# A change to a kernel

A Trainium2 kernel in Tile for eight cores. Each change is traced through the code before it is run; then its result is given, and at the end why.

## The inputs

From the reference program:

~~~python
kernel_name = 'mk_rec_standalone_d1_rec_r8_9c35a6'
_drawn_inputs = setup_float32
def setup_float32(seed: int=0):
    np.random.seed(seed)
    _w = jnp.asarray
    def _rec_inputs():
        import jax
        import jax.numpy as jnp
        _rk = jax.random.key(0)
        r_goods = -6.35064e-05 + 0.99983 * jax.random.normal(jax.random.fold_in(_rk, 1), (2048, 200, 32), jnp.float32)
        r_candidate_ad = -0.00499425 + 1.0058 * jax.random.normal(jax.random.fold_in(_rk, 2), (2048, 32), jnp.float32)
        return (r_goods, r_candidate_ad)
    r_goods, r_candidate_ad = _rec_inputs()
    def _L0_rec_setup():
        import jax, jax.numpy as jnp
        import numpy as np
        B, N, K = (1024, 200, 32)
        HID = 36
        IN_DIM = K * (K + 2)
        key = jax.random.key(0)
        ks = jax.random.split(key, 4)
        candidate_ad = jax.random.normal(ks[0], (B, K), dtype=jnp.float32)
        goods = jax.random.normal(ks[1], (B, N, K), dtype=jnp.float32)
        W1 = jax.random.normal(ks[2], (IN_DIM, HID), dtype=jnp.float32) * (1.0 / np.sqrt(IN_DIM))
        b1 = jnp.zeros((HID,), dtype=jnp.float32)
        W2 = jax.random.normal(ks[3], (HID, 1), dtype=jnp.float32) * (1.0 / np.sqrt(HID))
        b2 = jnp.zeros((1,), dtype=jnp.float32)
        return {'candidate_ad': candidate_ad, 'goods': goods, 'W1': W1, 'b1': b1, 'W2': W2, 'b2': b2}
    _L0_rec_all = _L0_rec_setup()
    _L0_rec_in = {k: v for k, v in _L0_rec_all.items() if k in ('W1', 'b1', 'W2', 'b2')}
    del _L0_rec_all
    return {'r_goods': r_goods, 'r_candidate_ad': r_candidate_ad, 'L0_rec_W1': _L0_rec_in['W1'], 'L0_rec_b1': _L0_rec_in['b1'], 'L0_rec_W2': _L0_rec_in['W2'], 'L0_rec_b2': _L0_rec_in['b2']}
def setup_float32(seed=0):
    import zlib
    import numpy as np
    out = dict(_drawn_inputs(seed))
    spreads = {'L0_rec_b1': (0.0, 0.352)}
    factors = {}
    for name, (base, spread) in spreads.items():
        noise = np.random.default_rng([zlib.crc32(name.encode()), seed]).standard_normal(out[name].shape)
        drawn = base * np.exp(spread * noise) if base else spread * noise
        out[name] = jnp.asarray(drawn.astype(out[name].dtype))
    for name, factor in factors.items():
        out[name] = (out[name] * factor).astype(out[name].dtype)
    return out
def setup_inputs():
    return {k: jnp.asarray(v).astype(jnp.bfloat16) for k, v in setup_float32(0).items()}
~~~

## The kernel

This version passes the check below.

~~~python
from concourse import mybir
import concourse.bass as bass
BF = mybir.dt.bfloat16
F32 = mybir.dt.float32
ACTF = mybir.ActivationFunctionType
ALU = mybir.AluOpType
ONES2 = 1.0019378662109375
def input_shard_spec():
    a = ("core_a", "core_b", "hbm")
    return {"r_goods": (a, None, None), "r_candidate_ad": (a, None)}
NT = 22
P0 = 6
BATCHES = [(0, 5), (5, 10), (10, 15), (15, 19), (19, 22)]
LGROUPS = [(0, 1), (1, 3), (3, 6), (6, 10), (10, 14), (14, 18), (18, 22)]
def kernel(tc, ins, outs):
    nc = tc.nc
    goods = ins["r_goods"]
    ad = ins["r_candidate_ad"]
    W1, b1, W2, b2 = (ins["L0_rec_" + s] for s in ("W1", "b1", "W2", "b2"))
    out = outs[0]
    def dram(ap, off, dims):
        return bass.AP(tensor=ap.tensor, offset=ap.offset + off, ap=dims)
    gf = goods[:, :, :]
    with tc.sbuf_pool(name="sb", bufs=1) as sb, \
            tc.psum_pool(name="ps", bufs=1) as ps, tc.psum_pool(name="pp", bufs=3) as pp:
        L = sb.tile([96, NT, 800], BF, name="L")
        L25 = sb.tile([100, 66, 256], BF, name="L25")
        G = [sb.tile([97, 800], BF, name=f"G{i}") for i in range(6)]
        BD = sb.tile([97, 88, 108], BF, name="BD")
        Dsb = sb.tile([96, 88, 36], BF, name="Dsb")
        Waug = sb.tile([33, 1152], BF, name="Waug")
        Whj = sb.tile([33, 36, 32], BF, name="Whj")
        Wk = sb.tile([33, 36], BF, name="Wk")
        adl = sb.tile([32, 256], BF, name="adl")
        adT = sb.tile([33, 264], BF, name="adT")
        bsb = sb.tile([22, 432], BF, name="bsb")
        W2BD = sb.tile([108, 3], BF, name="W2BD")
        b2b = sb.tile([100, 1], BF, name="b2b")
        b2f = sb.tile([100, 1], F32, name="b2f")
        A = [sb.tile([108, 828], BF, name=f"A{i}") for i in range(3)]
        mask1 = sb.tile([100, 4], BF, name="mask1")
        SI = sb.tile([128, 4, 32], BF, name="SI")
        w_sb = sb.tile([100, 66, 8], BF, name="w_sb")
        Wm = sb.tile([100, 66, 8, 4], BF, name="Wm")
        Y = sb.tile([128, 4, 264], BF, name="Y")
        R = sb.tile([128, 64], BF, name="R")
        every = sb.tile([128, 8, 64], BF, name="every")
        dum = sb.tile([1, 1], F32, name="dum")
        wps = ps.tile([128, 512], F32, name="wps")
        ops = ps.tile([128, 512], F32, name="ops")
        def load_L(t0, t1, eng):
            if t0 == 0:
                eng.dma_start(out=L[64:96, 0, :], in_=dram(gf, 0, [[800, 32], [1, 800]]))
            else:
                eng.dma_start(out=L[:, t0:t1, :], in_=dram(gf, (12 * t0 - 8) * 6400, [[800, 96], [76800, t1 - t0], [1, 800]]))
        def load_L25(c0, c1, eng):
            c0 = max(c0, 2)
            eng.dma_start(out=L25[:, c0:c1, :], in_=dram(gf, (4 * c0 - 8) * 6400, [[256, 100], [25600, c1 - c0], [1, 256]]))
        w1f = W1[:, :]
        with tc.manual_schedule():
            nc.sync.dma_start(out=adl[:].rearrange("p (a i) -> p a i", a=8), in_=ad.rearrange("(a p) i -> p a i", p=32))
            nc.scalar.dma_start(out=Waug[0:32, :], in_=dram(w1f, 64 * 36, [[1152, 32], [1, 1152]]))
            nc.scalar.dma_start(out=Waug[32:33, :], in_=dram(w1f, 32 * 36, [[1152, 1], [1, 1152]]))
            nc.sync.dma_start(out=Wk[0:32, :], in_=W1[0:32, :])
            nc.sync.dma_start(out=Wk[32:33, :], in_=b1.rearrange("(o h) -> o h", o=1))
            for (t0, t1) in LGROUPS[:3]:
                load_L(t0, t1, nc.sync)
            nc.gpsimd.memset(dum[:], 0.0)
            nc.gpsimd.memset(adT[0:32, 0:8], 0.0)
            nc.gpsimd.memset(adT[32:33, :].bitcast(F32), ONES2)
            nc.gpsimd.memset(W2BD[:], 0.0)
            for q in range(3):
                nc.gpsimd.dma_start(out=W2BD[36 * q:36 * q + 36, q:q + 1], in_=W2[:, :])
            nc.gpsimd.dma_start(out=b2b[:], in_=dram(b2[:], 0, [[0, 100], [1, 1]]))
            nc.scalar.activation(dum[:], dum[:], ACTF.Sigmoid)
            nc.vector.memset(BD[0:96, 0:4 * P0, :].bitcast(F32), 0.0)
            for i in range(6):
                nc.vector.memset(G[i][96:97, :].bitcast(F32), ONES2)
            nc.vector.memset(G[0][0:64, :].bitcast(F32), 0.0)
            nc.gpsimd.memset(BD[0:96, 4 * P0:, :].bitcast(F32), 0.0)
            for i in range(3):
                nc.gpsimd.memset(A[i][:, 800:828], 0.0)
            nc.gpsimd.memset(mask1[:], 1.0)
            nc.gpsimd.affine_select(out=mask1[:], in_=mask1[:], pattern=[[-25, 4]], compare_op=ALU.is_ge, fill=0.0, base=0, channel_multiplier=1)
            nc.gpsimd.affine_select(out=mask1[:], in_=mask1[:], pattern=[[25, 4]], compare_op=ALU.is_ge, fill=0.0, base=24, channel_multiplier=-1)
            nc.gpsimd.memset(SI[:], 0.0)
            nc.gpsimd.affine_select(out=SI[:], in_=SI[:], pattern=[[-32, 4], [-1, 32]], compare_op=ALU.not_equal, fill=1.0, base=0, channel_multiplier=1)
            nc.gpsimd.tensor_copy(b2f[:], b2b[:])
            nc.vector.transpose(adT[0:32, 8:264], adl[:])
            wj = Waug[:].rearrange("p (j h) -> p h j", h=36)
            nc.scalar.activation(Whj[:, 0:18, :], wj[:, 0:18, :], ACTF.Identity)
            nc.vector.tensor_copy(Whj[:, 18:36, :], wj[:, 18:36, :])
            adk = adT[:].rearrange("p (t c) -> p c t", c=12)
            for k in range(4):
                for q in range(3):
                    c = 36 * (3 * k + q)
                    nc.tensor.matmul(wps[0:22, c:c + 36], adk[:, 4 * q + k, :], Wk[:], start=True, stop=True)
            nc.scalar.activation(bsb[:], wps[0:22, 0:432], ACTF.Identity)
            nc.scalar.dma_start(out=BD[96:97, :, :].rearrange("p (t k) c -> p t (k c)", k=4), in_=bsb[:])
            adq = adT[:].rearrange("p (t q k) -> p q t k", q=3, k=4)
            def d_mm(dst, hs, t0, t1):
                n = 4 * (t1 - t0)
                for i, h in enumerate(hs):
                    for q in range(3):
                        nc.tensor.matmul(dst(i, n)[32 * q:32 * q + 32, :], Whj[:, h, :], adq[:, q, t0:t1, :], start=True, stop=True)
            Dv = Dsb[:].rearrange("p g h -> p h g")
            def diag(t0, t1, engs):
                for q in range(3):
                    engs[q].tensor_copy(BD[32 * q:32 * q + 32, 4 * t0:4 * t1, 36 * q:36 * q + 36].bitcast(F32),
                                        Dsb[32 * q:32 * q + 32, 4 * t0:4 * t1, :].bitcast(F32))
            def newP():
                return pp.tile([128, 4, 256], F32, name="P")
            P = newP()
            Pf = P[:].rearrange("p (a b) c -> p a (b c)", a=2)
            n0 = 4 * P0
            d_mm(lambda i, n: Pf[:, i // 18, (i % 18) * n0:(i % 18) * n0 + n0], range(36), 0, P0)
            nc.scalar.activation(Dv[:, 0:18, 0:n0], Pf[0:96, 0, 0:18 * n0].rearrange("p (h g) -> p h g", g=n0), ACTF.Identity)
            nc.vector.tensor_copy(Dv[:, 18:36, 0:n0], Pf[0:96, 1, 0:18 * n0].rearrange("p (h g) -> p h g", g=n0))
            def d_chunk(h0, h1):
                P = newP()
                Pf = P[:].rearrange("p (a b) c -> p a (b c)", a=2)
                d_mm(lambda i, n: Pf[:, i // 8, (i % 8) * 64:(i % 8) * 64 + 64], range(h0, h1), P0, NT)
                for a in range((h1 - h0 + 7) // 8):
                    m = min(8, h1 - h0 - 8 * a)
                    nc.scalar.activation(Dv[:, h0 + 8 * a:h0 + 8 * a + m, n0:], Pf[0:96, a, 0:64 * m].rearrange("p (h g) -> p h g", g=64), ACTF.Identity)
            def tr(T):
                g = G[T % 6]
                if T == 0:
                    nc.vector.transpose(g[64:96, :], L[64:96, 0, :])
                else:
                    nc.vector.transpose(g[0:96, :], L[:, T, :])
            def mm1(T):
                P = newP()
                g = G[T % 6][:].rearrange("p (nn k ng) -> p k ng nn", k=4, ng=8)
                for k in range(4):
                    nc.tensor.matmul(P[0:108, k, 0:200], BD[:, 4 * T + k, :], g[:, k], start=True, stop=True)
                a = A[T % 3]
                nc.scalar.activation(a[:, 0:800].rearrange("p (nn k n) -> p k nn n", nn=8, k=4),
                                     P[0:108, :, 0:200].rearrange("p k (n nn) -> p k nn n", nn=8), ACTF.Sigmoid)
            def mm2(T, bi):
                t0, _ = BATCHES[bi]
                a = A[T % 3]
                base = (bi % 2) * 256 + (T - t0) * 24
                wv = wps[:, base:base + 24].rearrange("p (q nn) -> p nn q", nn=8)
                for nn in range(8):
                    nc.tensor.matmul(wv[:, nn, :], a[:, nn * 100:nn * 100 + 128], W2BD[:], start=True, stop=True)
            def evac_w(bi):
                t0, t1 = BATCHES[bi]
                n = 24 * (t1 - t0)
                c0, c1 = 3 * t0, 3 * t1
                base = (bi % 2) * 256
                nc.scalar.activation(w_sb[:, c0:c1, :], wps[0:100, base:base + n].rearrange("p (c n) -> p c n", n=8), ACTF.Identity, bias=b2f[:, 0:1])
                m = 8 * (c1 - c0)
                nc.gpsimd.tensor_tensor(out=Wm[:, c0:c1].rearrange("p c n k -> p (c n) k"),
                                        in0=w_sb[:, c0:c1, :].rearrange("p c n -> p (c n)").unsqueeze(2).to_broadcast([100, m, 4]),
                                        in1=mask1[:].unsqueeze(1).to_broadcast([100, m, 4]), op=ALU.mult)
            def mm3(bi):
                t0, t1 = BATCHES[bi]
                c0, c1 = 3 * t0, 3 * t1
                base = (bi % 2) * 256
                for c in range(max(c0, 2), c1):
                    o = ops[:, base + 16 * (c - c0):base + 16 * (c - c0) + 16]
                    for hf in range(2):
                        nc.tensor.matmul(o, L25[:, c, 128 * hf:128 * hf + 128],
                                         Wm[:, c, 4 * hf:4 * hf + 4, :].rearrange("p n k -> p (n k)"), start=(hf == 0), stop=(hf == 1))
                a0 = max(c0, 2)
                nc.vector.tensor_copy(Y[:, :, 4 * a0:4 * c1].rearrange("p n (c k) -> p c n k", k=4),
                                      ops[:, base + 16 * (a0 - c0):base + 16 * (c1 - c0)].rearrange("p (c n k) -> p c n k", n=4, k=4))
            diag(0, P0, [nc.vector, nc.vector, nc.vector])
            tr(0)
            tr(1)
            late = [(LGROUPS[3], BATCHES[0]), (LGROUPS[4], BATCHES[1]), (LGROUPS[5], BATCHES[2]), (LGROUPS[6], BATCHES[3])]
            for (a, b) in late:
                load_L(a[0], a[1], nc.sync)
                load_L25(3 * b[0], 3 * b[1], nc.sync)
            load_L25(3 * BATCHES[4][0], 3 * BATCHES[4][1], nc.sync)
            end_of = {b[1] - 1: i for i, b in enumerate(BATCHES)}
            batch_of = {t: i for i, b in enumerate(BATCHES) for t in range(*b)}
            pend = None
            for s in range(NT):
                if s + 2 < NT:
                    tr(s + 2)
                mm1(s)
                if s == 0:
                    d_chunk(0, 16)
                if s == 1:
                    d_chunk(16, 32)
                if s == 2:
                    d_chunk(32, 36)
                    diag(P0, NT, [nc.gpsimd] * 3)
                if s >= 1:
                    mm2(s - 1, batch_of[s - 1])
                    if pend is not None:
                        mm3(pend)
                        pend = None
                    if s - 1 in end_of:
                        pend = end_of[s - 1]
                        evac_w(pend)
            mm2(NT - 1, batch_of[NT - 1])
            if pend is not None:
                mm3(pend)
            evac_w(4)
            mm3(4)
            Yv = Y[:, :, 8:264].rearrange("p n (b t) -> p n t b", t=2)
            for hf in range(2):
                for n in range(4):
                    nc.tensor.matmul(wps[:, 256 + 32 * hf:256 + 32 * hf + 32], Yv[:, n, hf, :], SI[:, n, :], start=(n == 0), stop=(n == 3))
            nc.vector.tensor_copy(R[:], wps[:, 256:320])
        with tc.collective(replica_groups=[list(range(8))], shared_outs=[every[:]], sems=1) as cc:
            (recv,) = cc.sems
            cc.remote_dma_broadcast_einops(every[:], R[:], remote_sem=recv, repeat="R p f -> S p R f")
            cc.wait_inc(recv, 16, acquire=[every[:]])
        nc.sync.dma_start(out=out[:, :].flatten().rearrange("(r p f) -> p r f", r=8, p=128), in_=every[:])
~~~

## The check

Each version is built for the chip and then run in the instruction-level simulator with its race detector on. The run must end, and the outputs must be finite and agree with the reference within bounds. A version can fail by a data race, a semaphore race, a deadlock, NaN or inf, wrong values, a read of memory that it has not written, or a refusal by the build. The simulator fills memory that was never written with NaN and refuses most reads of bytes that still belong to an earlier tile. Tile gives a tile its slot at its first write; tiles of one tag take their slots in the order in which the code first writes them, while other ready work may be reordered; a deadlock over slots is found when the kernel is built.

## Change 1, to the kernel above

~~~diff
--- before.py
+++ after.py
@@ -9,9 +9,10 @@
     a = ("core_a", "core_b", "hbm")
     return {"r_goods": (a, None, None), "r_candidate_ad": (a, None)}
 NT = 22
-P0 = 6
-BATCHES = [(0, 5), (5, 10), (10, 15), (15, 19), (19, 22)]
-LGROUPS = [(0, 1), (1, 3), (3, 6), (6, 10), (10, 14), (14, 18), (18, 22)]
+NG = 8
+NA = 4
+DG = 4
+BATCHES = [(0, 5), (5, 10), (10, 15), (15, 20), (20, 22)]
 def kernel(tc, ins, outs):
     nc = tc.nc
     goods = ins["r_goods"]
@@ -25,19 +26,20 @@
             tc.psum_pool(name="ps", bufs=1) as ps, tc.psum_pool(name="pp", bufs=3) as pp:
         L = sb.tile([96, NT, 800], BF, name="L")
         L25 = sb.tile([100, 66, 256], BF, name="L25")
-        G = [sb.tile([97, 800], BF, name=f"G{i}") for i in range(6)]
-        BD = sb.tile([97, 88, 108], BF, name="BD")
+        G = [sb.tile([97, 800], BF, name=f"G{i}") for i in range(NG)]
+        BD = sb.tile([97, 88, 128], BF, name="BD")
         Dsb = sb.tile([96, 88, 36], BF, name="Dsb")
         Waug = sb.tile([33, 1152], BF, name="Waug")
         Whj = sb.tile([33, 36, 32], BF, name="Whj")
         Wk = sb.tile([33, 36], BF, name="Wk")
         adl = sb.tile([32, 256], BF, name="adl")
         adT = sb.tile([33, 264], BF, name="adT")
-        bsb = sb.tile([22, 432], BF, name="bsb")
+        bsb = sb.tile([22, 4, 108], BF, name="bsb")
+        w2c = sb.tile([108, 1], BF, name="w2c")
         W2BD = sb.tile([108, 3], BF, name="W2BD")
         b2b = sb.tile([100, 1], BF, name="b2b")
         b2f = sb.tile([100, 1], F32, name="b2f")
-        A = [sb.tile([108, 828], BF, name=f"A{i}") for i in range(3)]
+        A = [sb.tile([108, 828], BF, name=f"A{i}") for i in range(NA)]
         mask1 = sb.tile([100, 4], BF, name="mask1")
         SI = sb.tile([128, 4, 32], BF, name="SI")
         w_sb = sb.tile([100, 66, 8], BF, name="w_sb")
@@ -48,112 +50,107 @@
         dum = sb.tile([1, 1], F32, name="dum")
         wps = ps.tile([128, 512], F32, name="wps")
         ops = ps.tile([128, 512], F32, name="ops")
-        def load_L(t0, t1, eng):
+        def load_L(t0, t1):
             if t0 == 0:
-                eng.dma_start(out=L[64:96, 0, :], in_=dram(gf, 0, [[800, 32], [1, 800]]))
+                nc.sync.dma_start(out=L[64:96, 0, :], in_=dram(gf, 0, [[800, 32], [1, 800]]))
             else:
-                eng.dma_start(out=L[:, t0:t1, :], in_=dram(gf, (12 * t0 - 8) * 6400, [[800, 96], [76800, t1 - t0], [1, 800]]))
-        def load_L25(c0, c1, eng):
-            c0 = max(c0, 2)
-            eng.dma_start(out=L25[:, c0:c1, :], in_=dram(gf, (4 * c0 - 8) * 6400, [[256, 100], [25600, c1 - c0], [1, 256]]))
+                nc.sync.dma_start(out=L[:, t0:t1, :], in_=dram(gf, (12 * t0 - 8) * 6400, [[800, 96], [76800, t1 - t0], [1, 800]]))
+        def load_L25(t0, t1):
+            c0, c1 = max(3 * t0, 2), 3 * t1
+            nc.sync.dma_start(out=L25[:, c0:c1, :], in_=dram(gf, (4 * c0 - 8) * 6400, [[256, 100], [25600, c1 - c0], [1, 256]]))
         w1f = W1[:, :]
         with tc.manual_schedule():
+            nc.scalar.dma_start(out=Waug[0:32, :], in_=dram(w1f, 64 * 36, [[1152, 32], [1, 1152]]))
             nc.sync.dma_start(out=adl[:].rearrange("p (a i) -> p a i", a=8), in_=ad.rearrange("(a p) i -> p a i", p=32))
-            nc.scalar.dma_start(out=Waug[0:32, :], in_=dram(w1f, 64 * 36, [[1152, 32], [1, 1152]]))
-            nc.scalar.dma_start(out=Waug[32:33, :], in_=dram(w1f, 32 * 36, [[1152, 1], [1, 1152]]))
-            nc.sync.dma_start(out=Wk[0:32, :], in_=W1[0:32, :])
+            nc.sync.dma_start(out=Waug[32:33, :], in_=dram(w1f, 32 * 36, [[1152, 1], [1, 1152]]))
+            nc.scalar.dma_start(out=Wk[0:32, :], in_=W1[0:32, :])
             nc.sync.dma_start(out=Wk[32:33, :], in_=b1.rearrange("(o h) -> o h", o=1))
-            for (t0, t1) in LGROUPS[:3]:
-                load_L(t0, t1, nc.sync)
+            load_L(0, 1)
+            load_L(1, 3)
+            load_L(3, 6)
             nc.gpsimd.memset(dum[:], 0.0)
             nc.gpsimd.memset(adT[0:32, 0:8], 0.0)
             nc.gpsimd.memset(adT[32:33, :].bitcast(F32), ONES2)
-            nc.gpsimd.memset(W2BD[:], 0.0)
-            for q in range(3):
-                nc.gpsimd.dma_start(out=W2BD[36 * q:36 * q + 36, q:q + 1], in_=W2[:, :])
-            nc.gpsimd.dma_start(out=b2b[:], in_=dram(b2[:], 0, [[0, 100], [1, 1]]))
             nc.scalar.activation(dum[:], dum[:], ACTF.Sigmoid)
-            nc.vector.memset(BD[0:96, 0:4 * P0, :].bitcast(F32), 0.0)
-            for i in range(6):
+            nc.vector.memset(G[0][0:64, :].bitcast(F32), 0.0)
+            for i in range(2):
                 nc.vector.memset(G[i][96:97, :].bitcast(F32), ONES2)
-            nc.vector.memset(G[0][0:64, :].bitcast(F32), 0.0)
-            nc.gpsimd.memset(BD[0:96, 4 * P0:, :].bitcast(F32), 0.0)
-            for i in range(3):
-                nc.gpsimd.memset(A[i][:, 800:828], 0.0)
-            nc.gpsimd.memset(mask1[:], 1.0)
-            nc.gpsimd.affine_select(out=mask1[:], in_=mask1[:], pattern=[[-25, 4]], compare_op=ALU.is_ge, fill=0.0, base=0, channel_multiplier=1)
-            nc.gpsimd.affine_select(out=mask1[:], in_=mask1[:], pattern=[[25, 4]], compare_op=ALU.is_ge, fill=0.0, base=24, channel_multiplier=-1)
-            nc.gpsimd.memset(SI[:], 0.0)
-            nc.gpsimd.affine_select(out=SI[:], in_=SI[:], pattern=[[-32, 4], [-1, 32]], compare_op=ALU.not_equal, fill=1.0, base=0, channel_multiplier=1)
-            nc.gpsimd.tensor_copy(b2f[:], b2b[:])
+            nc.gpsimd.memset(BD[0:96, 0:4 * DG, :].bitcast(F32), 0.0)
+            for i in range(2, NG):
+                nc.gpsimd.memset(G[i][96:97, :].bitcast(F32), ONES2)
+            nc.gpsimd.memset(BD[0:96, 4 * DG:, :].bitcast(F32), 0.0)
             nc.vector.transpose(adT[0:32, 8:264], adl[:])
             wj = Waug[:].rearrange("p (j h) -> p h j", h=36)
-            nc.scalar.activation(Whj[:, 0:18, :], wj[:, 0:18, :], ACTF.Identity)
-            nc.vector.tensor_copy(Whj[:, 18:36, :], wj[:, 18:36, :])
+            nc.vector.tensor_copy(Whj[:, 0:20, :], wj[:, 0:20, :])
+            nc.scalar.activation(Whj[:, 20:36, :], wj[:, 20:36, :], ACTF.Identity)
             adk = adT[:].rearrange("p (t c) -> p c t", c=12)
             for k in range(4):
                 for q in range(3):
                     c = 36 * (3 * k + q)
                     nc.tensor.matmul(wps[0:22, c:c + 36], adk[:, 4 * q + k, :], Wk[:], start=True, stop=True)
-            nc.scalar.activation(bsb[:], wps[0:22, 0:432], ACTF.Identity)
-            nc.scalar.dma_start(out=BD[96:97, :, :].rearrange("p (t k) c -> p t (k c)", k=4), in_=bsb[:])
+            nc.vector.tensor_copy(bsb[:].rearrange("p k c -> p (k c)"), wps[0:22, 0:432])
+            load_L(6, 10)
+            nc.sync.dma_start(out=BD[96:97, :, 0:108].rearrange("p (t k) c -> p t k c", k=4), in_=bsb[:])
             adq = adT[:].rearrange("p (t q k) -> p q t k", q=3, k=4)
-            def d_mm(dst, hs, t0, t1):
-                n = 4 * (t1 - t0)
-                for i, h in enumerate(hs):
+            Dv = Dsb[:].rearrange("p g h -> p h g")
+            def newP():
+                return pp.tile([128, 4, 256], F32, name="P")
+            for h0 in range(0, 36, 10):
+                m = min(10, 36 - h0)
+                P = newP()
+                Pf = P[:].rearrange("p (a b) c -> p a (b c)", a=2)
+                for i in range(m):
                     for q in range(3):
-                        nc.tensor.matmul(dst(i, n)[32 * q:32 * q + 32, :], Whj[:, h, :], adq[:, q, t0:t1, :], start=True, stop=True)
-            Dv = Dsb[:].rearrange("p g h -> p h g")
+                        nc.tensor.matmul(Pf[32 * q:32 * q + 32, i // 5, (i % 5) * 88:(i % 5) * 88 + 88], Whj[:, h0 + i, :], adq[:, q], start=True, stop=True)
+                for a in range(2):
+                    mm = min(5, m - 5 * a)
+                    if mm <= 0:
+                        continue
+                    nc.scalar.activation(Dv[:, h0 + 5 * a:h0 + 5 * a + mm, :], Pf[0:96, a, 0:88 * mm].rearrange("p (h g) -> p h g", g=88), ACTF.Identity)
             def diag(t0, t1, engs):
                 for q in range(3):
-                    engs[q].tensor_copy(BD[32 * q:32 * q + 32, 4 * t0:4 * t1, 36 * q:36 * q + 36].bitcast(F32),
-                                        Dsb[32 * q:32 * q + 32, 4 * t0:4 * t1, :].bitcast(F32))
-            def newP():
-                return pp.tile([128, 4, 256], F32, name="P")
-            P = newP()
-            Pf = P[:].rearrange("p (a b) c -> p a (b c)", a=2)
-            n0 = 4 * P0
-            d_mm(lambda i, n: Pf[:, i // 18, (i % 18) * n0:(i % 18) * n0 + n0], range(36), 0, P0)
-            nc.scalar.activation(Dv[:, 0:18, 0:n0], Pf[0:96, 0, 0:18 * n0].rearrange("p (h g) -> p h g", g=n0), ACTF.Identity)
-            nc.vector.tensor_copy(Dv[:, 18:36, 0:n0], Pf[0:96, 1, 0:18 * n0].rearrange("p (h g) -> p h g", g=n0))
-            def d_chunk(h0, h1):
-                P = newP()
-                Pf = P[:].rearrange("p (a b) c -> p a (b c)", a=2)
-                d_mm(lambda i, n: Pf[:, i // 8, (i % 8) * 64:(i % 8) * 64 + 64], range(h0, h1), P0, NT)
-                for a in range((h1 - h0 + 7) // 8):
-                    m = min(8, h1 - h0 - 8 * a)
-                    nc.scalar.activation(Dv[:, h0 + 8 * a:h0 + 8 * a + m, n0:], Pf[0:96, a, 0:64 * m].rearrange("p (h g) -> p h g", g=64), ACTF.Identity)
+                    o = BD[32 * q:32 * q + 32, 4 * t0:4 * t1, 36 * q:36 * q + 36].bitcast(F32)
+                    i = Dsb[32 * q:32 * q + 32, 4 * t0:4 * t1, :].bitcast(F32)
+                    if engs[q] is nc.scalar:
+                        nc.scalar.activation(o, i, ACTF.Copy)
+                    else:
+                        engs[q].tensor_copy(o, i)
             def tr(T):
-                g = G[T % 6]
+                g = G[T % NG]
                 if T == 0:
                     nc.vector.transpose(g[64:96, :], L[64:96, 0, :])
                 else:
                     nc.vector.transpose(g[0:96, :], L[:, T, :])
             def mm1(T):
                 P = newP()
-                g = G[T % 6][:].rearrange("p (nn k ng) -> p k ng nn", k=4, ng=8)
+                g = G[T % NG][:].rearrange("p (nn k ng) -> p k ng nn", k=4, ng=8)
                 for k in range(4):
-                    nc.tensor.matmul(P[0:108, k, 0:200], BD[:, 4 * T + k, :], g[:, k], start=True, stop=True)
-                a = A[T % 3]
+                    nc.tensor.matmul(P[:, k, 0:200], BD[:, 4 * T + k, :], g[:, k], start=True, stop=True)
+                a = A[T % NA]
                 nc.scalar.activation(a[:, 0:800].rearrange("p (nn k n) -> p k nn n", nn=8, k=4),
                                      P[0:108, :, 0:200].rearrange("p k (n nn) -> p k nn n", nn=8), ACTF.Sigmoid)
             def mm2(T, bi):
                 t0, _ = BATCHES[bi]
-                a = A[T % 3]
+                a = A[T % NA]
                 base = (bi % 2) * 256 + (T - t0) * 24
                 wv = wps[:, base:base + 24].rearrange("p (q nn) -> p nn q", nn=8)
                 for nn in range(8):
                     nc.tensor.matmul(wv[:, nn, :], a[:, nn * 100:nn * 100 + 128], W2BD[:], start=True, stop=True)
-            def evac_w(bi):
+            def evac_w(bi, last=False):
                 t0, t1 = BATCHES[bi]
                 n = 24 * (t1 - t0)
                 c0, c1 = 3 * t0, 3 * t1
                 base = (bi % 2) * 256
+                m = 8 * (c1 - c0)
+                wo = Wm[:, c0:c1].rearrange("p c n k -> p (c n) k")
+                mk = mask1[:].unsqueeze(1).to_broadcast([100, m, 4])
+                if last:
+                    nc.vector.scalar_tensor_tensor(out=wo, in0=wps[0:100, base:base + n].unsqueeze(2).to_broadcast([100, m, 4]),
+                                                   scalar=b2f[:, 0:1], in1=mk, op0=ALU.add, op1=ALU.mult)
+                    return
                 nc.scalar.activation(w_sb[:, c0:c1, :], wps[0:100, base:base + n].rearrange("p (c n) -> p c n", n=8), ACTF.Identity, bias=b2f[:, 0:1])
-                m = 8 * (c1 - c0)
-                nc.gpsimd.tensor_tensor(out=Wm[:, c0:c1].rearrange("p c n k -> p (c n) k"),
-                                        in0=w_sb[:, c0:c1, :].rearrange("p c n -> p (c n)").unsqueeze(2).to_broadcast([100, m, 4]),
-                                        in1=mask1[:].unsqueeze(1).to_broadcast([100, m, 4]), op=ALU.mult)
+                nc.gpsimd.tensor_tensor(out=wo, in0=w_sb[:, c0:c1, :].rearrange("p c n -> p (c n)").unsqueeze(2).to_broadcast([100, m, 4]),
+                                        in1=mk, op=ALU.mult)
             def mm3(bi):
                 t0, t1 = BATCHES[bi]
                 c0, c1 = 3 * t0, 3 * t1
@@ -166,41 +163,49 @@
                 a0 = max(c0, 2)
                 nc.vector.tensor_copy(Y[:, :, 4 * a0:4 * c1].rearrange("p n (c k) -> p c n k", k=4),
                                       ops[:, base + 16 * (a0 - c0):base + 16 * (c1 - c0)].rearrange("p (c n k) -> p c n k", n=4, k=4))
-            diag(0, P0, [nc.vector, nc.vector, nc.vector])
-            tr(0)
-            tr(1)
-            late = [(LGROUPS[3], BATCHES[0]), (LGROUPS[4], BATCHES[1]), (LGROUPS[5], BATCHES[2]), (LGROUPS[6], BATCHES[3])]
-            for (a, b) in late:
-                load_L(a[0], a[1], nc.sync)
-                load_L25(3 * b[0], 3 * b[1], nc.sync)
-            load_L25(3 * BATCHES[4][0], 3 * BATCHES[4][1], nc.sync)
+            for T in range(4):
+                tr(T)
+            diag(0, DG, [nc.scalar, nc.vector, nc.gpsimd])
+            diag(DG, 10, [nc.gpsimd] * 3)
+            diag(10, NT, [nc.gpsimd] * 3)
+            nc.sync.dma_start(out=w2c[:], in_=dram(W2[:, :], 0, [[0, 3], [1, 36], [1, 1]]))
+            nc.sync.dma_start(out=b2b[:], in_=dram(b2[:], 0, [[0, 100], [1, 1]]))
+            nc.gpsimd.affine_select(out=W2BD[:], in_=w2c[:].to_broadcast([108, 3]), pattern=[[-36, 3]], compare_op=ALU.is_ge, fill=0.0, base=0, channel_multiplier=1)
+            nc.gpsimd.affine_select(out=W2BD[:], in_=W2BD[:], pattern=[[36, 3]], compare_op=ALU.is_ge, fill=0.0, base=35, channel_multiplier=-1)
+            for i in range(NA):
+                nc.gpsimd.memset(A[i][:, 800:828], 0.0)
+            nc.gpsimd.memset(mask1[:], 1.0)
+            nc.gpsimd.affine_select(out=mask1[:], in_=mask1[:], pattern=[[-25, 4]], compare_op=ALU.is_ge, fill=0.0, base=0, channel_multiplier=1)
+            nc.gpsimd.affine_select(out=mask1[:], in_=mask1[:], pattern=[[25, 4]], compare_op=ALU.is_ge, fill=0.0, base=24, channel_multiplier=-1)
+            nc.gpsimd.tensor_copy(b2f[:], b2b[:])
+            nc.gpsimd.memset(SI[:], 0.0)
+            nc.gpsimd.affine_select(out=SI[:], in_=SI[:], pattern=[[-32, 4], [-1, 32]], compare_op=ALU.not_equal, fill=1.0, base=0, channel_multiplier=1)
+            load_L(10, 14)
+            load_L25(0, 5)
+            load_L(14, 18)
+            load_L25(5, 10)
+            load_L(18, 22)
+            for b in BATCHES[2:]:
+                load_L25(*b)
+            batch_of = {t: i for i, b in enumerate(BATCHES) for t in range(*b)}
             end_of = {b[1] - 1: i for i, b in enumerate(BATCHES)}
-            batch_of = {t: i for i, b in enumerate(BATCHES) for t in range(*b)}
-            pend = None
-            for s in range(NT):
-                if s + 2 < NT:
-                    tr(s + 2)
-                mm1(s)
-                if s == 0:
-                    d_chunk(0, 16)
-                if s == 1:
-                    d_chunk(16, 32)
-                if s == 2:
-                    d_chunk(32, 36)
-                    diag(P0, NT, [nc.gpsimd] * 3)
-                if s >= 1:
-                    mm2(s - 1, batch_of[s - 1])
-                    if pend is not None:
-                        mm3(pend)
-                        pend = None
-                    if s - 1 in end_of:
-                        pend = end_of[s - 1]
-                        evac_w(pend)
-            mm2(NT - 1, batch_of[NT - 1])
-            if pend is not None:
-                mm3(pend)
-            evac_w(4)
-            mm3(4)
+            pend = []
+            for s in range(NT + 2):
+                if 4 <= s + 4 < NT:
+                    tr(s + 4)
+                if s < NT:
+                    mm1(s)
+                T = s - 2
+                if pend and pend[0][0] == s:
+                    mm3(pend.pop(0)[1])
+                if T >= 0:
+                    mm2(T, batch_of[T])
+                    if T in end_of:
+                        bi = end_of[T]
+                        evac_w(bi, last=bi == len(BATCHES) - 1)
+                        pend.append((s + 3, bi))
+            for _, bi in pend:
+                mm3(bi)
             Yv = Y[:, :, 8:264].rearrange("p n (b t) -> p n t b", t=2)
             for hf in range(2):
                 for n in range(4):
~~~

### Trace

1. The diff, hunk by hunk.
 - Constants: `P0` and `LGROUPS` go; `NG = 8`, `NA = 4`, `DG = 4`; the last batches become (15, 20) and (20, 22).
 - Tiles: eight G; `BD` grows from `[97, 88, 108]` to `[97, 88, 128]`; `bsb` becomes `[22, 4, 108]`; `w2c` is new; four A.
 - Loads: all L and L25 loads go on sync; Waug and Wk DMAs change queue.
 - Setup: memsets of BD and G row 96 move between vector and gpsimd; mask1, SI, W2BD and b2f move later; W2BD is built by `affine_select` from `w2c`.
 - Bias row: vector evacuates `bsb`; the DMA writes `BD[96:97, :, 0:108]`.
 - D: four chunks of ten h over all 22 T, through pool tag P; diag over three ranges, one copy on ScalarE.
 - mm1 writes all 128 partitions of P; evac_w gains a vector form for the last batch.
 - Loop: tr runs four ahead, mm2 two behind, mm3 three steps after its evac.

2. PSUM space. P is `[128, 4, 256]` F32, 4096 bytes, two banks; three slots take six banks, and wps and ops take one each. The total is eight, the whole of PSUM, as before.

3. D chunks. h0 = 0, 10, 20, 30 with m = 10, 10, 10, 6. The output columns are `(i % 5) * 88` to +88, at most 352 + 88 = 440 of 512, so each stays in a bank. For m = 6, a = 1 gives mm = 1, columns 0:88, exactly what i = 5 wrote. `adq[:, q]` is 22 by 4 = 88 columns, all of them written by the memset of columns 0:8, the transpose into 8:264 and the memset of row 32. All reads lie inside written columns.

4. Does a slot of tag P wait for ever? D takes P slots 0, 1, 2, 0, then mm1 takes 1, 2, 0 and so on. Each tile's release needs only an ACT read that depends on its own matmuls. From the D chunks on, the ACT queue holds the D evacuations, then the diag copy, then the sigmoids with the `evac_w` activations of batches 0 to 2 between them and that of batch 3 after the last, in the code's order. No cycle appears.

5. diag by ScalarE: `nc.scalar.activation(o, i, ACTF.Copy)` moves pairs of bf16 as fp32. The widths are 36 bf16, 18 words, on offsets 36q * 2 = 0, 72, 144 bytes, aligned to 4. The new BD pitch of 256 bytes is also aligned. The exponent comes from the high bf16 of the pair, which is finite here. Groups 0:16, 16:40 and 40:88 cover all 88.

6. W2BD. `w2c` holds W2 three times over 108 partitions. The first select keeps p - 36q >= 0, the second 35 + 36q - p >= 0, so column q keeps p in 36q to 36q + 35. That equals the removed three DMAs. The DMA pairs `[108, 1]` with dims 3, 36, 1, 108 elements on both sides; how the builder matches the dims is not printed. The earlier bsb DMA already paired `[1, 22, 432]` with `[22, 432]`, which does not settle this form, so no fault rests on it.

7. L, G and L25. tr(0..3) use loads (0,1), (1,3), (3,6). At s = 0 tr(4); at s = 2 tr(6) needs load (6,10), issued before the BD row DMA; at s = 17 tr(21) needs (18,22). G[T % 8]: tr(8) at s = 4 rewrites G[0], last read by mm1(0). Row 96 of all eight G is memset, i = 0, 1 on vector and 2 to 7 on gpsimd. L25 parts run c = 2:15, 15:30, 30:45, 45:60, 60:66, without a gap.

8. A and mm2. mm2(T) runs at s = T + 2 after mm1(s); A[T % 4] and A[(T + 2) % 4] differ. For nn = 7 the columns are 700:828, and 800:828 is memset for all four A. This read is covered.

9. Batches. T = 4, 9, 14, 19 end at s = 6, 11, 16, 21, with mm3 due at s = 9, 14, 19, 24; the loop ends at s = 23, so batches 3 and 4 go through `for _, bi in pend`. wps uses at most 120 columns per half and ops 240. The final matmuls use wps 256:320, whose batch 3 values were already evacuated. The order is sound.

10. Last evac_w: in0 is PSUM, 48 columns broadcast by 4; mask1 and b2f are in SBUF. One tensor input from PSUM is what the Trainium skill's PSUM page permits VectorE. m = 8 * 6 = 48 matches n = 24 * 2.

11. BD, by its writers. `nc.gpsimd.memset(BD[0:96, 0:4 * DG, :]...)` and its partner write partitions 0:96, all 128 columns. diag writes partitions 0:96, columns 0:108. Partition 96 is written only by `nc.sync.dma_start(out=BD[96:97, :, 0:108]...)`. Is there any writer of partition 96, columns 108:128? Searching the setup, the other row-96 memsets name G, not BD. None exists; 20 columns in each of 88 groups, 40 bytes per group, stay unwritten.

12. Are those bytes read? mm1(0), k = 0: `nc.tensor.matmul(P[:, k, 0:200], BD[:, 4 * T + k, :], g[:, k], ...)`. The stationary operand is all 97 partitions by 128 columns of group 0, so row 96, columns 108:128 are loaded. The same holds for T = 11 (groups 44 to 47) and T = 21 (84 to 87). In the old kernel BD had 108 columns and the DMA filled row 96 entirely, so the widening opened the hole.

13. How far does it spread? By lhsT.T @ rhs, columns 108:128 feed only P partitions 108:128. The activation reads `P[0:108, ...]`, so the NaN never reaches A, Y or `every`. The read itself still happens at mm1(0), on every schedule; with NaN as fill the matmul would yield NaN in partitions 108:128 of P.

14. Weighing. The certain fault is the unwritten row-96 tail of BD, met at the first mm1. No data race, slot cycle or wrong value was found elsewhere; the w2c DMA form is unproved. Since the NaN remains in unread rows, an output fault is not expected, and the expected report is the read of never-written memory, with NaN on the way as the near alternative.

Verdict before the run: it reads memory that it has not written, or goes out of bounds (chance of passing: 8 in 100).

### Result

The version read memory that it had not written, or went out of bounds.

~~~text
concourse.bass_interp.WorkerFailure: Worker process crashed during simulation: 1 (exit code 1), 2 (exit code 1), 3 (exit code 1), 4 (exit code 1), 5 (exit code 1), 6 (exit code 1), 7 (exit code 1), 8 (exit code 1)
Worker 1 raised RuntimeError: Attempt to read data for sbuf tensor BD_113 (id: 16) accessed memory that's partially uninitialized
(The other workers' errors are in this exception's `raised`, and on stderr.)
~~~

## Trying a fix

Steps 11 to 13 found this fault. The message's "BD_113" is tile `BD`, and "partially uninitialized" is partition 96, columns 108:128. A repair can write that tail before mm1(0); a separate memset keeps the 128-column operand and leaves the bias DMA untouched.

~~~diff
--- before.py
+++ after.py
@@ -77,4 +77,5 @@
                 nc.vector.memset(G[i][96:97, :].bitcast(F32), ONES2)
             nc.gpsimd.memset(BD[0:96, 0:4 * DG, :].bitcast(F32), 0.0)
+            nc.gpsimd.memset(BD[96:97, :, 108:128].bitcast(F32), 0.0)
             for i in range(2, NG):
                 nc.gpsimd.memset(G[i][96:97, :].bitcast(F32), ONES2)
~~~

The memset zeroes 20 columns in all 88 groups of partition 96, and the DMA fills 0:108, so every stationary read is covered. The two writes share no byte. Offset 216 bytes, width 40 and pitch 256 divide by 4, so the F32 view is legal. No tile is added. The remaining risk is a second fault hidden behind mm1(0), such as in the vector form of `evac_w` or the `w2c` DMA's values; the trace found none. Chance of passing: 88 in 100.

The patched version passed the check.

The run confirms that the unwritten tail was the only fault the check met, and no second one showed behind it; the patched version was not run on a chip. The patch cures the fault for the check and keeps the 128-column operand. It adds one Pool memset, which `mm1(0)` must also await. Widening the group memsets to `BD[0:97, ...]` would also cover the tail, but would overlap the bias DMA's bytes and order it behind them.

## Why change 1 failed

The rule that decides the case is the check's own: an ordinary (not transposing) matmul's read of memory never written is refused, whether or not an output depends on it. In the first kernel `BD` had 108 columns and the bias DMA wrote all of row 96, so no operand reached past written bytes.

By `lhsT.T @ rhs`, as the Trainium skill's TensorE page gives it, the tail feeds only rows of P that the sigmoid leaves out.

On a chip. Only the checker objects to this; by the code and the pages no harm to the result on a chip follows (not run).

The trace in hindsight. The verdict before the run was right. Steps 11 and 12 decided it: one writer of partition 96, covering 108 of 128 columns, against a matmul that loads all 128. Both hold on recounting, and step 13 correctly keeps the tail out of the outputs.

Step 6 left the `w2c` DMA form open, since the builder's matching of dims is not printed. The simulation started, so the build accepted it, and the patched version retains it and passes.

To carry over. When a change widens a matmul's stationary tile beyond its useful columns, list the writers of every partition row, the bias row included, and check that together they cover the new columns, even where the extra output rows are never read.
